# A change to a kernel

A Trainium2 kernel in raw Bass. Each change is traced through the code before it is run; then its result is given, and at the end why.

## The inputs

From the reference program:

~~~python
kernel_name = 'mk_dlrm_tower_d1_rec_r8_e28dc5'
~~~

The reference program's inputs, by name, type and shape:

~~~text
dense_ctx: float32 [512, 16]
ids: int32 [512, 39]
tbl_0: float32 [125000, 16]
tbl_1: float32 [12500, 16]
tbl_2: float32 [125000, 16]
tbl_3: float32 [125000, 16]
tbl_4: float32 [1250, 16]
tbl_5: float32 [125000, 16]
tbl_6: float32 [125000, 16]
tbl_7: float32 [12500, 16]
tbl_8: float32 [1250, 16]
tbl_9: float32 [125000, 16]
tbl_10: float32 [1000, 16]
tbl_11: float32 [1250, 16]
tbl_12: float32 [1250, 16]
tbl_13: float32 [1250, 16]
tbl_14: float32 [12500, 16]
tbl_15: float32 [12500, 16]
tbl_16: float32 [12500, 16]
tbl_17: float32 [1250, 16]
tbl_18: float32 [1000, 16]
tbl_19: float32 [12500, 16]
tbl_20: float32 [1000, 16]
tbl_21: float32 [1250, 16]
tbl_22: float32 [125000, 16]
tbl_23: float32 [125000, 16]
tbl_24: float32 [1000, 16]
tbl_25: float32 [1000, 16]
tbl_26: float32 [1000, 16]
tbl_27: float32 [12500, 16]
tbl_28: float32 [1000, 16]
tbl_29: float32 [12500, 16]
tbl_30: float32 [1250, 16]
tbl_31: float32 [1000, 16]
tbl_32: float32 [125000, 16]
tbl_33: float32 [1000, 16]
tbl_34: float32 [1250, 16]
tbl_35: float32 [12500, 16]
tbl_36: float32 [125000, 16]
tbl_37: float32 [1250, 16]
tbl_38: float32 [1000, 16]
W_top1: float32 [400, 512]
b_top1: float32 [512]
W_top2: float32 [512, 256]
b_top2: float32 [256]
W_top3: float32 [256, 1]
L0_rec_W0: float32 [128, 1521]
L0_rec_b0: float32 [128]
L0_rec_W1: float32 [128, 4992]
L0_rec_b1: float32 [128]
L0_rec_W2: float32 [128, 4992]
L0_rec_b2: float32 [128]
~~~

## The kernel

This version passes the check below. Parts that the changes do not touch are left out, as marked.

~~~python
from contextlib import ExitStack
import numpy as np
import concourse.bass as bass
from concourse import mybir
F32 = mybir.dt.float32
F32R = mybir.dt.float32r
BF16 = mybir.dt.bfloat16
I32 = mybir.dt.int32
ALU = mybir.AluOpType
ACT = mybir.ActivationFunctionType
AX = mybir.AxisListType
BATCH, FIELDS, DIM, HID = 512, 39, 16, 128
P = 128
TILE = 512
ROWS = TILE // DIM
# ... lines 16 to 21 stand in the diff
J_GROUP, K_GROUP = 8, 16
A_GROUPS = -(-FIELDS // J_GROUP)
B_GROUPS = HID // K_GROUP
PAIRS = A_GROUPS * B_GROUPS // 2
A_PAIRS = B_GROUPS // 2
RING, RING_LOW = 5, 4
SUB = TILE // P
SUB_ROWS = P // DIM
QUART = DIM // 4
TOP1, TOP2 = 512, 256
L2_ROWS = P
# ... lines 33 to 45 stand in the diff
        def sb(name, shape, dt=F32):
            return ctx.enter_context(nc.sbuf_tensor(name, shape, dt))
        def sem(name):
            return ctx.enter_context(nc.semaphore(name))
        idx = sb("idx", [P, BLOCKS, FIELDS], I32)
        emb = sb("emb", [P, 2, FIELDS * DIM])
# ... lines 52 to 75 stand in the diff
        selT_sb = sel_sb[:, SEL0 + SELA:SEL_COLUMNS]
        mask_sb = sb("mask_sb", [P, SUB_ROWS])
        eye_sb = sb("eye_sb", [P, P])
        bias_sb = sb("bias_sb", [P, 4])
# ... lines 80 to 96 stand in the diff
        top_flat = x1_rep[:].rearrange("p b c -> p (b c)")
# ... lines 98 to 104 stand in the diff
        h2 = h_flat[:, TOP1 // P * BATCH:(TOP1 + TOP2) // P * BATCH].rearrange("p (c n) -> p c n", c=TOP2 // P)
        bank = [ctx.enter_context(nc.psum_tensor(f"bank{i}", [P, TILE], F32)) for i in range(8)]
        bank_a, bank_s, bank_x1, bank_x2, bank_r2 = bank[0:2], bank[2:4], bank[4], [bank[5], bank[7]], bank[6]
        bank_h1, bank_l2 = [bank_x1, bank_x2[0], bank_r2, bank_a[0]], bank_a[1]
        bank_prep = [bank_r2, bank_x1]
# ... lines 110 to 117 stand in the diff
        high_ready = sem("high_ready")
        rest_ready = sem("rest_ready")
        mid_ready = sem("mid_ready")
        low_ready = sem("low_ready")
# ... lines 122 to 129 stand in the diff
        x1_pooled = sem("x1_pooled")
        a_ready = sem("a_ready")
        z_ready = sem("z_ready")
        z_high_ready = sem("z_high_ready")
        z_low_dve = sem("z_low_dve")
        z_low_pool = sem("z_low_pool")
        used = sem("used")
        x2_ready = sem("x2_ready")
        x2_pooled = sem("x2_pooled")
        x0_turned = sem("x0_turned")
        x2_turned = sem("x2_turned")
        diag_ready = sem("diag_ready")
        x2T_ready = sem("x2T_ready")
        g_done = sem("g_done")
        g_ready = sem("g_ready")
        l2_done = sem("l2_done")
        res2_ready = sem("res2_ready")
        h1_done, h1_ready, h2_done, h2_ready, y_done, y_ready = (
            sem(n) for n in ("h1_done", "h1_ready", "h2_done", "h2_ready", "y_done", "y_ready"))
        def wait(eng, semaphore, value):
            if not isinstance(value, int) or value > 0:
                eng.wait_ge(semaphore, value)
# ... lines 152 to 158 stand in the diff
                return (blk - 1) * per_block + low_count_in(who, 1, q, i)
            return low_count_in(who, blk, q, i)
# ... lines 161 to 167 stand in the diff
            i -= back
            if i < 0:
                i, q = i + PAIRS, q - 1
            if q < 0:
                if isinstance(blk, int) and blk == 0:
                    return None
                q += PER_BLOCK
# ... lines 175 to 184 stand in the diff
                return []
            return [(late, quarter, 4 * (blk + 1) + quarter)
                    for late, quarter in {0: [(1, 0)], 1: [(1, 1)], 2: [(0, 2), (1, 3)]}.get(q, [])]
        def has_next(blk, q):
            return not (isinstance(blk, int) and PER_BLOCK * blk + q == STEPS - 1)
        def is_step(blk, q, n):
            return isinstance(blk, int) and PER_BLOCK * blk + q == n
        def parity(blk):
            return blk % 2 if isinstance(blk, int) else blk * (-1) + 2
        def tile_columns(blk, q, at=0, size=TILE):
# ... lines 195 to 198 left out
        def next_block_columns(blk, quarter):
            half = (1 - parity(blk)) if isinstance(blk, int) else blk - 1
            cols = parts[:, bass.ds(half * (P * DIM), P * DIM)].rearrange("p (b d) -> p b d", d=DIM)
            return cols[:, :, QUART * quarter:QUART * (quarter + 1)]
        block = ctx.enter_context(nc.Block())
# ... lines 204 to 214 stand in the diff
                if isinstance(t, int) and t == 0:
                    sp.wait_ge(x1_ready, 1)
                for pair in range(A_PAIRS):
                    wait(sp, z_ready, PAIRS * (t - 1) + PAIRS - A_PAIRS + pair + 1 if has_tile_before(t) else 0)
                    for b in (2 * pair, 2 * pair + 1):
                        rows = x1[K_GROUP * b:K_GROUP * (b + 1), :]
                        sp.dma_start(x1_rep[:, b, :], rows.unsqueeze(1).to_broadcast([K_GROUP, J_GROUP, TILE])
                                     ).then_inc(x1_spread[pair], DMA_INC)
# ... lines 223 to 244 left out
        def _(pool):
            def gather(blk, f):
                pool.indirect_dma_start(emb[:, blk % 2, f * DIM:(f + 1) * DIM], None, tables[f],
                                        bass.IndirectOffsetOnAxis(ap=idx[:, blk, f:f + 1], axis=0)
                                        ).then_inc(gathered[blk], DMA_INC)
            def gather_next():
                blk, f = todo.pop(0)
                if f == 0:
                    pool.wait_ge(turned, 4 * (blk - 1))
                    wait(pool, gathered[blk], (blk - 2) * FIELDS * DMA_INC)
                gather(blk, f)
            pool.wait_ge(idx_in, DMA_INC)
            for b in range(2):
# ... lines 258 to 266 stand in the diff
                        pool.wait_ge(z_high_ready, PAIRS * step + i + 1)
# ... lines 268 to 274 stand in the diff
            def copy(dst, src):
# ... lines 276 to 284 stand in the diff
                    wait(act, parts_ready, number)
# ... lines 286 to 292 stand in the diff
                act.wait_ge(low_ready, number + 1)
                copy(cols[0:2 * FIELDS], part_mid[0:2 * FIELDS]).then_inc(mid_stacked, 1)
# ... lines 295 to 304 stand in the diff
                nc.scalar.activation(x1[:], bank_x1[:], ACT.Identity, bias=bias_sb[:, 0:1]).then_inc(x1_ready, 1)
            def diagonal(n):
                act.wait_ge(x0_turned, n)
# ... lines 308 to 333 stand in the diff
                nc.scalar.activation(res[:, 2, bass.ds(number * L2_ROWS, L2_ROWS)], src[:, 0:L2_ROWS], ACT.Identity,
                                     bias=bias_sb[:, 3:4]).then_inc(res2_ready, 1)
# ... lines 336 to 343 stand in the diff
                quarter_mid(m, first_rest[m], first_mid[m])
# ... lines 345 to 351 stand in the diff
                for q in range(PER_BLOCK):
                    n = PER_BLOCK * blk + q
                    t = n + 1
# ... lines 355 to 367 stand in the diff
                            if i == (5, 15)[late]:
                                quarter_high(number, bank_prep[late], part_high)
                            if i == (7, 17)[late]:
                                quarter_mid(number, rest, part_mid)
                            if i == (9, 19)[late]:
                                quarter_stack(blk, quarter, number)
# ... lines 374 to 382 stand in the diff
                        wait(act, used, PAIRS * n + i + 1 - RING)
                        copy(Z_high[:, i % RING, :], Z[:, i % RING, :]).then_inc(z_high_ready, 1)
            steps(0, emb[:, 1, :], gathered[1], FIELDS * DMA_INC)
            emb_flat = emb[:].rearrange("p a b -> p (a b)")
            with act.Fori(1, BLOCKS - 1) as blk:
                steps(blk, emb_flat[:, bass.ds((blk - 1) * (FIELDS * DIM), FIELDS * DIM)],
# ... lines 389 to 399 stand in the diff
                nc.scalar.activation(h1[:, m, :], bank_h1[m][:], ACT.Relu, bias=bt1_sb[:, m:m + 1]).then_inc(h1_ready, 1)
            for m in range(TOP2 // P):
                act.wait_ge(h2_done, m + 1)
                nc.scalar.activation(h2[:, m, :], bank_s[m][:], ACT.Relu, bias=bt2_sb[:, m:m + 1]).then_inc(h2_ready, 1)
            act.wait_ge(y_done, 1)
            copy(y_sb, bank_l2[0:1, :]).then_inc(y_ready, 1)
        @block.vector
# ... lines 407 to 439 stand in the diff
                dve.wait_ge(z_high_ready, PAIRS * n + i + 1)
                wait(dve, used, PAIRS * n + i + 1 - RING_LOW)
                nc.vector.tensor_tensor(Z_low[:, i % RING_LOW, :], Z[:, i % RING, :], Z_high[:, i % RING, :].bitcast(F32),
# ... lines 443 to 450 stand in the diff
            dve.wait_ge(gathered[0], FIELDS * DMA_INC)
            first_rows = emb[:, 0, :].rearrange("p (f d) -> p d f", d=DIM)
            for m in range(4):
                nc.vector.tensor_copy(first_stage[m], first_rows[:, QUART * m:QUART * (m + 1), :].unsqueeze(2)
                                      .to_broadcast([P, QUART, PARTS, FIELDS])).then_inc(first_staged, 1)
            for m in range(4):
                quarter_rest(m, bank[m], first_high[m], first_rest[m])
            for m in range(4):
                quarter_low(-1, m, m, first_rest[m], first_mid[m])
                dve.wait_ge(low_ready, m + 1)
                nc.vector.tensor_copy(next_block_columns(-1, m)[0:2 * FIELDS],
# ... lines 462 to 468 stand in the diff
                    n = PER_BLOCK * blk + q
                    t = n + 1
                    todo = preps(blk, q)
# ... lines 472 to 484 stand in the diff
                            if i == (9, 19)[late]:
                                quarter_low(blk, quarter, number, rest, part_mid)
                        a, b = i // A_PAIRS, 2 * (i % A_PAIRS)
                        if i % A_PAIRS == 0:
                            dve.wait_ge(a_ready, A_GROUPS * n + a + 1)
                        if i < A_PAIRS:
                            dve.wait_ge(x1_spread[i], 2 * DMA_INC * (n + 1))
# ... lines 492 to 494 left out
                        nc.vector.tensor_tensor(
                            Z[:, i % RING, :].rearrange("p (u c) -> p u c", u=2),
# ... lines 497 to 517 stand in the diff
            def turn_quarter(src, dst):
                for d in range(QUART):
                    last = nc.tensor.transpose(dst[0:STACK, P * d:P * (d + 1)],
                                               src[:, d].rearrange("p a f -> p (a f)"), eye_sb[:])
                last.then_inc(turned, 1)
# ... lines 523 to 536 stand in the diff
            def high_products(n, q, i):
                pe.wait_ge(z_high_ready, PAIRS * n + i + 1)
# ... lines 539 to 542 left out
            def low_products(at):
                blk, q, i = at
                wait_low(pe, blk, q, i)
                for u in range(2):
                    last = mm(bank_x2[q % 2][:], w1_high[:, 2 * i + u, :], Z_low[:, i % RING_LOW, u * TILE:(u + 1) * TILE],
                              start=False, stop=(i == PAIRS - 1 and u == 1))
                last.then_inc(used, 1)
            def turn_x0(blk, q):
                for s in range(SUB):
# ... lines 552 to 561 stand in the diff
                    pe.wait_ge(diag_ready, n)
# ... lines 563 to 569 stand in the diff
                    pe.wait_ge(g_ready, PER_BLOCK * SUB * (number + 1))
                    wait(pe, res2_ready, number)
                last = mm(dst[:, 0:L2_ROWS], w2_sb[:, j, :], G[:, j, :], start=(j == 0), stop=(j == FIELDS - 1))
# ... lines 573 to 593 stand in the diff
            pe.wait_ge(w2_in, DMA_INC)
            def turned_before(blk, q):
# ... lines 596 to 607 stand in the diff
                    t = n + 1
                    todo = preps(blk, q)
                    for i in range(PAIRS):
                        if has_next(blk, q):
# ... lines 612 to 631 stand in the diff
                                    pe.wait_ge(x1_ready, t + 1)
                                else:
                                    wait(pe, res2_ready, blk)
                                pe.wait_ge(stage_ready, number - 3)
                                turn_quarter(stage, bank_prep[late])
# ... lines 637 to 652 stand in the diff
                                for j in range(3 * i, min(3 * i + 3, FIELDS)):
                                    l2_product(blk - 1, j)
                        if i % A_PAIRS == 1:
                            a = i // A_PAIRS
                            if a + 2 < A_GROUPS or has_next(blk, q):
                                pe.wait_ge(z_ready, PAIRS * n + A_PAIRS * (a + 1))
# ... lines 659 to 667 left out
                        late = before(blk, q, i, 1)
                        if late is not None:
                            low_products(late)
            def top1(m, c, weights, start=False, stop=False):
                rows = P if c < 3 else DIM
                rhs = res[:, c, :] if c < 3 else dense_sb
                return mm(bank_h1[m][:], weights[0:rows, m * P:(m + 1) * P], rhs, start=start, stop=stop)
            def top1_early(m):
                pe.wait_ge(early_in, 3 * DMA_INC)
                pe.wait_ge(x1_pooled, STEPS)
                top1(m, 0, wt1_early[:, 0], start=True)
                top1(m, 3, wt1_early[:, 1])
            steps(0)
# ... lines 681 to 702 stand in the diff
            for c in range(TOP1 // P):
                pe.wait_ge(h1_ready, c + 1)
                for m in range(TOP2 // P):
                    last = mm(bank_s[m][:], wt2_sb[:, c, m * P:(m + 1) * P], h1[:, c, :], start=(c == 0), stop=(c == 3))
                    if c == TOP1 // P - 1:
                        last.then_inc(h2_done, 1)
            for c in range(TOP2 // P):
                pe.wait_ge(h2_ready, c + 1)
                last = mm(bank_l2[0:1, :], wt3_sb[:, c:c + 1], h2[:, c, :], start=(c == 0), stop=(c == 1))
            last.then_inc(y_done, 1)
def layouts(v):
    f = np.arange(FIELDS)
# ... lines 715 to 733 stand in the diff
            j = J_GROUP * a + p % J_GROUP
            if j < FIELDS:
                selA[[j, j + FIELDS, j + 2 * FIELDS], a, p] = 1
    selT = np.tile(np.eye(FIELDS, dtype=np.float32), (PARTS, 1))
    w1 = np.zeros((HID, A_GROUPS * J_GROUP, HID), np.float32)
    w1[:, :FIELDS] = v["L0_rec_W1"].reshape(HID, FIELDS, HID)
    w1 = w1.reshape(HID, A_GROUPS, J_GROUP, B_GROUPS, K_GROUP).transpose(4, 2, 1, 3, 0).reshape(P, -1)
# ... lines 741 to 747 stand in the diff
        "wt1": v["W_top1"],
        "wt2": v["W_top2"],
        "wt3": v["W_top3"].reshape(TOP2 // P, P).T,
# ... lines 751 to 757 stand in the diff
def kernel(**inputs):
# ... lines 759 to 771 left out
~~~

## The check

Each version is built for the chip and then run in the instruction-level simulator with its race detector on. The run must end, and the outputs must be finite and agree with the reference within bounds. A version can fail by a data race, a semaphore race, a deadlock, NaN or inf, wrong values, a read of memory that it has not written, or a refusal by the build. The simulator fills memory that was never written with NaN and refuses most reads of bytes that still belong to an earlier tile.

## Change 1, to the kernel above

~~~diff
--- before.py
+++ after.py
@@ -16,6 +16,7 @@
 STEPS = BATCH // ROWS
 BLOCKS = BATCH // P
 PER_BLOCK = STEPS // BLOCKS
+G_COLUMNS = FIELDS + 1
 PARTS = 3
 STACK = PARTS * FIELDS
 L0_TILES = 7
@@ -33,13 +34,16 @@
 LOW_LAG = 3
 DMA_INC = 16
 CONSTANTS = 7
-SEL0, SELA = (L0_TILES + 1) * STACK, A_GROUPS * P
+SEL0, SELA = L0_TILES * STACK, A_GROUPS * P
 SEL_COLUMNS = SEL0 + SELA + FIELDS
-def pool_doubles(block):
-    return 14 if block == BLOCKS - 1 else 12
-def takers(first_step, last_block):
-    n = 0 if first_step else pool_doubles(BLOCKS - 1 if last_block else 0)
-    return ["pool" if (i + 1) * n // PAIRS > i * n // PAIRS else "dve" for i in range(PAIRS)]
+MEMBERS = L0_TILES * FIELDS
+SQUARES = L0_TILES - 1
+POOL_DOUBLES = [9, 11, 11, 12] + 2 * [12, 13, 12, 12] + [15, 15, 15, 15]
+POOL_START = 6
+def takers(step):
+    first = POOL_START if step == 0 else 0
+    n, of = POOL_DOUBLES[step], PAIRS - first
+    return ["dve"] * first + ["pool" if (i + 1) * n // of > i * n // of else "dve" for i in range(of)]
 def build(nc, ids, tables, dense, w0a, w0b, w1, w2, wt1, wt2, wt3, bias, bt1, bt2, selections, mask, eye, out):
     ctx = ExitStack()
     with ctx:
@@ -52,24 +56,27 @@
         parts = sb("parts", [STACK, 2 * P * DIM], BF16)
         w1_high = sb("w1_high", [P, A_GROUPS * B_GROUPS, HID], F32R)
         w1_low = sb("w1_low", [P, A_GROUPS * B_GROUPS, HID], F32R)
-        w0_sb = sb("w0_sb", [STACK, L0_TILES, HID])
+        w0_high = sb("w0_high", [STACK, L0_TILES, HID], F32R)
+        w0_low = sb("w0_low", [STACK, L0_TILES, HID], F32R)
         w2_sb = sb("w2_sb", [P, FIELDS, HID])
         Z = sb("Z", [P, RING, 2 * TILE])
         Z_high = sb("Z_high", [P, RING, 2 * TILE], F32R)
         Z_low = sb("Z_low", [P, RING_LOW, 2 * TILE], F32R)
-        z0 = sb("z0", [STACK, 2, TILE])
-        x0_rep = sb("x0_rep", [STACK, TILE])
+        z0_odd = sb("z0_odd", [STACK, TILE])
+        z0_high = sb("z0_high", [STACK, 2, TILE], F32R)
+        z0_low = sb("z0_low", [STACK, 2, TILE], F32R)
         x1 = sb("x1", [P, TILE])
         x1_rep = sb("x1_rep", [P, B_GROUPS, TILE])
-        x2 = sb("x2", [P, 2, TILE])
+        x2 = sb("x2", [P, TILE])
         x2T = sb("x2T", [P, SUB, P])
-        x0_diag = sb("x0_diag", [P, SUB, SUB_ROWS, FIELDS])
-        G = sb("G", [P, FIELDS, L2_ROWS])
+        x0_diag = sb("x0_diag", [P, SUB, SUB_ROWS, G_COLUMNS])
+        G = sb("G", [P, G_COLUMNS, L2_ROWS])
         res = sb("res", [P, 3, BATCH])
-        stage = sb("stage", [P, QUART, PARTS, FIELDS])
+        prep_sb = sb("prep_sb", [P, P * QUART])
+        stage = prep_sb[:, 0:QUART * PARTS * FIELDS].rearrange("p (d a f) -> p d a f", d=QUART, a=PARTS)
+        rest = prep_sb[0:STACK, :].rearrange("p (b d) -> p b d", d=QUART)
         part_high = sb("part_high", [STACK, P, QUART], BF16)
         part_mid = sb("part_mid", [STACK, P, QUART], BF16)
-        rest = sb("rest", [STACK, P, QUART])
         sel_sb = sb("sel_sb", [STACK, SEL_COLUMNS], BF16)
         sel0_sb = sel_sb[:, 0:SEL0].rearrange("p (t m) -> p t m", m=STACK)
         selA_sb = sel_sb[:, SEL0:SEL0 + SELA].rearrange("p (a m) -> p a m", m=P)
@@ -80,17 +87,21 @@
         bt1_sb = sb("bt1_sb", [P, TOP1 // P])
         bt2_sb = sb("bt2_sb", [P, TOP2 // P])
         wt3_sb = sb("wt3_sb", [P, TOP2 // P])
+        z0 = [x2T[:].rearrange("p a b -> p (a b)")[0:STACK, :], z0_odd[:]]
         w1_stage = Z[:].rearrange("p r c -> p (r c)")[:, 0:A_GROUPS * B_GROUPS * HID]
-        sel_stage = G[:].rearrange("p j b -> p (j b)")[0:STACK, 0:SEL_COLUMNS]
-        w0b_stage = x0_diag[:].rearrange("p s b j -> p (s b j)")[0:STACK, 0:L0_TILES * HID]
+        setup_flat = G[:].rearrange("p j b -> p (j b)")[0:STACK]
+        sel_stage = setup_flat[:, 0:SEL_COLUMNS]
+        members = setup_flat[:, SEL_COLUMNS:SEL_COLUMNS + MEMBERS].rearrange("p (t f) -> p t f", f=FIELDS)
+        sel_end = SEL_COLUMNS + MEMBERS
+        w0_stage, w0b_stage = (setup_flat[:, sel_end + n * L0_TILES * HID:sel_end + (n + 1) * L0_TILES * HID]
+                               for n in range(2))
         first = x1_rep[:].rearrange("p b c -> p (b c)").rearrange("p (m c) -> p m c", m=4)
         HALF = P * QUART // 2
         def as_quarter(ap):
             return ap.rearrange("p (b d) -> p b d", d=QUART)
         first_stage = [ap[:, 0:QUART * PARTS * FIELDS].rearrange("p (d a f) -> p d a f", d=QUART, a=PARTS) for ap in
-                       (x1[:], x2[:, 0, :], x2[:, 1, :], x2T[:].rearrange("p a b -> p (a b)"))]
-        def as_quarter_flat(tile):
-            return tile[:].rearrange("p b d -> p (b d)")
+                       (x1[:], x2[:], x2T[:].rearrange("p a b -> p (a b)"),
+                        G[:].rearrange("p j b -> p (j b)")[:, G_COLUMNS * L2_ROWS - TILE:])]
         first_rest = [as_quarter(first[0:STACK, m, 0:P * QUART]) for m in range(4)]
         first_high = [as_quarter(first[0:STACK, m, 2 * HALF:3 * HALF].bitcast(BF16)) for m in range(4)]
         first_mid = [as_quarter(first[0:STACK, m, 3 * HALF:4 * HALF].bitcast(BF16)) for m in range(4)]
@@ -98,7 +109,7 @@
         wt1_sb = top_flat[:, 0:2 * TOP1].rearrange("p (c n) -> p c n", c=2)
         wt2_sb = top_flat[:, 2 * TOP1:2 * TOP1 + TOP1 // P * TOP2].rearrange("p (c n) -> p c n", c=TOP1 // P)
         wt1_early = emb[:].rearrange("p a b -> p (a b)")[:, 0:2 * TOP1].rearrange("p (c n) -> p c n", c=2)
-        dense_sb = as_quarter_flat(rest)[0:DIM, :]
+        dense_sb = prep_sb[0:DIM, :]
         h_flat = Z[:].rearrange("p r c -> p (r c)")
         h1 = h_flat[:, 0:TOP1 // P * BATCH].rearrange("p (c n) -> p c n", c=TOP1 // P)
         y_sb = h_flat[0:1, (TOP1 + TOP2) // P * BATCH:((TOP1 + TOP2) // P + 1) * BATCH]
@@ -110,8 +121,10 @@
         idx_in, w1_in, w0_in, w0b_in, w2_in = (sem(n) for n in ("idx_in", "w1_in", "w0_in", "w0b_in", "w2_in"))
         const_in, early_in, top_in, y_out = (sem(n) for n in ("const_in", "early_in", "top_in", "y_out"))
         gathered = [sem("gathered0"), sem("gathered1")] + [sem("gathered_later")] * (BLOCKS - 2)
-        w1_high_ready, w1_low_ready, w0_ready, bias_ready, sel_ready = (
-            sem(n) for n in ("w1_high_ready", "w1_low_ready", "w0_ready", "bias_ready", "sel_ready"))
+        w1_high_ready, w1_low_ready, w0_summed, w0_ready, w0_high_ready, w0_low_ready, bias_ready, sel_ready = (
+            sem(n) for n in ("w1_high_ready", "w1_low_ready", "w0_summed", "w0_ready", "w0_high_ready",
+                             "w0_low_ready", "bias_ready", "sel_ready"))
+        taken_off = sem("taken_off")
         stage_ready = sem("stage_ready")
         first_staged = sem("first_staged")
         turned = sem("turned")
@@ -122,8 +135,10 @@
         mid_stacked = sem("mid_stacked")
         parts_ready = sem("parts_ready")
         l0_spread = sem("l0_spread")
-        x0_rep_ready = sem("x0_rep_ready")
         z0_ready = sem("z0_ready")
+        z0_high_ready = sem("z0_high_ready")
+        z0_low_ready = sem("z0_low_ready")
+        l0_high_done = sem("l0_high_done")
         l0_done = sem("l0_done")
         x1_ready = sem("x1_ready")
         x1_spread = [sem(f"x1_spread{i}") for i in range(A_PAIRS)]
@@ -152,7 +167,7 @@
         def part_wait(eng):
             eng.wait_ge(const_in, CONSTANTS * DMA_INC)
         def taker(blk, q, i):
-            return takers(isinstance(blk, int) and blk == 0 and q == 0, isinstance(blk, int) and blk == BLOCKS - 1)[i]
+            return takers(PER_BLOCK * (blk if isinstance(blk, int) else 1) + q)[i]
         def low_count(who, blk, q, i):
             if not isinstance(blk, int):
                 per_block = low_count(who, 2, 0, -1) - low_count(who, 1, 0, -1)
@@ -161,7 +176,7 @@
         def low_count_in(who, blk, q, i):
             n = 0
             for step in range(PER_BLOCK * blk + q + 1):
-                kinds = takers(step == 0, step // PER_BLOCK == BLOCKS - 1)
+                kinds = takers(step)
                 n += sum(k == who for k in (kinds if step < PER_BLOCK * blk + q else kinds[:i + 1]))
             return n
         def before(blk, q, i, back):
@@ -175,10 +190,7 @@
                 blk = blk - 1
             return blk, q, i
         def wait_low(eng, blk, q, i):
-            if isinstance(blk, int):
-                who = takers(blk == 0 and q == 0, blk == BLOCKS - 1)[i]
-            else:
-                who = takers(False, False)[i]
+            who = taker(blk, q, i)
             eng.wait_ge(z_low_pool if who == "pool" else z_low_dve, low_count(who, blk, q, i))
         def preps(blk, q):
             if isinstance(blk, int) and blk == BLOCKS - 1:
@@ -204,11 +216,11 @@
         @block.sync
         def _(sp):
             sp.dma_start(idx[:], ids).then_inc(idx_in, DMA_INC)
-            for dst, src in ((eye_sb[:], eye), (sel_stage, selections), (mask_sb[:], mask),
+            for dst, src in ((eye_sb[:], eye), (setup_flat[:, 0:sel_end], selections), (mask_sb[:], mask),
                              (bias_sb[:, 0:3], bias), (bt1_sb[:], bt1), (bt2_sb[:], bt2), (wt3_sb[:], wt3)):
                 sp.dma_start(dst, src).then_inc(const_in, DMA_INC)
             sp.dma_start(w1_stage, w1).then_inc(w1_in, DMA_INC)
-            sp.dma_start(w0_sb[:], w0a).then_inc(w0_in, DMA_INC)
+            sp.dma_start(w0_stage, w0a).then_inc(w0_in, DMA_INC)
             sp.dma_start(w0b_stage, w0b).then_inc(w0b_in, DMA_INC)
             sp.dma_start(w2_sb[:], w2).then_inc(w2_in, DMA_INC)
             def spread_x1(t):
@@ -258,9 +270,7 @@
                 for f in range(FIELDS):
                     gather(b, f)
             todo = [(b, f) for b in range(2, BLOCKS) for f in range(FIELDS)]
-            for _ in range(20):
-                gather_next()
-            for step in range(1, STEPS):
+            for step in range(STEPS):
                 blk, q = divmod(step, PER_BLOCK)
                 for i in range(PAIRS):
                     if taker(blk, q, i) == "pool":
@@ -268,7 +278,7 @@
                         wait(pool, used, PAIRS * step + i + 1 - RING_LOW)
                         pool.tensor_tensor(Z_low[:, i % RING_LOW, :], Z[:, i % RING, :],
                                            Z_high[:, i % RING, :].bitcast(F32), ALU.subtract).then_inc(z_low_pool, 1)
-                    if todo and (i % 2 == 0 if step < 3 else i % 5 in (0, 2)):
+                    if todo and step > 0 and i % 5 in ((0, 2, 4) if step < 4 else (0, 2)):
                         gather_next()
         @block.scalar
         def _(act):
@@ -276,9 +286,9 @@
                 return nc.scalar.copy(dst, src)
             def stage_quarter(rows, quarter, number):
                 part_wait(act)
-                wait(act, turned, number)
+                wait(act, low_ready, number)
                 src = rows.rearrange("p (f d) -> p d f", d=DIM)[:, QUART * quarter:QUART * (quarter + 1), :]
-                copy(stage[:], src.unsqueeze(2).to_broadcast([P, QUART, PARTS, FIELDS])).then_inc(stage_ready, 1)
+                copy(stage, src.unsqueeze(2).to_broadcast([P, QUART, PARTS, FIELDS])).then_inc(stage_ready, 1)
             def quarter_high(number, src, dst):
                 act.wait_ge(turned, number + 1)
                 if dst is part_high:
@@ -286,7 +296,7 @@
                 copy(dst[:], src[0:STACK, :].rearrange("p (d b) -> p b d", d=QUART)).then_inc(high_ready, 1)
             def quarter_mid(number, src, dst):
                 act.wait_ge(rest_ready, number + 1)
-                copy(dst[:], src[:]).then_inc(mid_ready, 1)
+                copy(dst[:], src).then_inc(mid_ready, 1)
             def quarter_stack(blk, quarter, number):
                 cols = next_block_columns(blk, quarter)
                 part_wait(act)
@@ -295,10 +305,16 @@
                 part_wait(act)
                 act.wait_ge(mid_stacked, number + 1)
                 copy(cols[0:FIELDS], part_high[0:FIELDS]).then_inc(parts_ready, 1)
-            def evacuate_x0_rep(t):
-                act.wait_ge(l0_spread, (L0_TILES + 1) * t + 1)
-                wait(act, z0_ready, L0_TILES * t)
-                copy(x0_rep[:], bank_s[0][0:STACK, :]).then_inc(x0_rep_ready, 1)
+            def square(t, k):
+                z = z0[k % 2]
+                if k == 0:
+                    wait(act, g_done, SUB * (t - 2))
+                act.wait_ge(l0_spread, L0_TILES * t + k + 1)
+                wait(act, z0_low_ready, L0_TILES * t + max(k - 1, 0))
+                nc.scalar.activation(z, bank_s[k % 2][0:STACK, :], ACT.Square).then_inc(z0_ready, 1)
+                act.wait_ge(z0_ready, L0_TILES * t + k + 1)
+                wait(act, l0_high_done, L0_TILES * t + max(k - 1, 0))
+                copy(z0_high[:, k % 2, :], z).then_inc(z0_high_ready, 1)
             def evacuate_x1(t):
                 act.wait_ge(l0_done, L0_TILES * (t + 1))
                 wait(act, x1_pooled, t)
@@ -308,26 +324,31 @@
                 wait(act, g_done, SUB * (n - 1))
                 x0_cols = bank_s[0][:, 0:SUB * FIELDS].rearrange("p (s j) -> p s j", j=FIELDS)
                 for b in range(SUB_ROWS):
-                    last = nc.scalar.activation(x0_diag[:, :, b, :], x0_cols, ACT.Copy, scale=mask_sb[:, b:b + 1])
+                    last = nc.scalar.activation(x0_diag[:, :, b, 0:FIELDS], x0_cols, ACT.Copy, scale=mask_sb[:, b:b + 1])
                 last.then_inc(diag_ready, 1)
-            def evacuate_x2(n, parity):
+            def evacuate_x2(n, q):
                 act.wait_ge(used, PAIRS * n)
-                wait(act, x2_turned, n - 2)
-                wait(act, x2_pooled, n - 2)
-                nc.scalar.activation(x2[:, parity, :], bank_x2[parity][:], ACT.Identity,
+                wait(act, x2_turned, n - 1)
+                nc.scalar.activation(x2[:], bank_x2[q % 2][:], ACT.Identity,
                                      bias=bias_sb[:, 1:2]).then_inc(x2_ready, 1)
-            def evacuate_x2T(n):
+            def evacuate_x2T(n, squares_done):
                 act.wait_ge(x2_turned, n)
                 wait(act, g_done, SUB * (n - 1))
+                wait(act, z0_low_ready, squares_done)
                 copy(x2T[:].rearrange("p a b -> p (a b)"), bank_s[1][:]).then_inc(x2T_ready, 1)
             def evacuate_g(n, tile, sub, blocks_done):
                 act.wait_ge(g_done, SUB * (n - 1) + sub + 1)
                 if tile == 0 and sub == 0:
                     wait(act, l2_done, blocks_done)
+                    wait(act, x2_pooled, blocks_done)
                 at = ROWS * tile + SUB_ROWS * sub
                 copy(G[:, :, at:at + SUB_ROWS].rearrange("p j b -> p b j"),
-                     bank_s[sub % 2][:, 0:SUB_ROWS * FIELDS].rearrange("p (b j) -> p b j", j=FIELDS)
+                     bank_s[sub % 2][:, 0:SUB_ROWS * G_COLUMNS].rearrange("p (b j) -> p b j", j=G_COLUMNS)
                      ).then_inc(g_ready, 1)
+            def keep_pooled_x2(number):
+                part_wait(act)
+                act.wait_ge(g_ready, PER_BLOCK * SUB * (number + 1))
+                copy(res[:, 1, bass.ds(number * P, P)], G[:, FIELDS, :]).then_inc(x2_pooled, 1)
             def evacuate_res2(number, src=bank_r2):
                 part_wait(act)
                 act.wait_ge(l2_done, number + 1)
@@ -336,8 +357,11 @@
             act.wait_ge(const_in, CONSTANTS * DMA_INC)
             nc.scalar.mul(bias_sb[:, 3:4], bias_sb[:, 2:3], float(DIM)).then_inc(bias_ready, 1)
             copy(sel_sb[:], sel_stage).then_inc(sel_ready, 1)
+            copy(x0_diag[:, :, :, FIELDS], mask_sb[:].unsqueeze(1).to_broadcast([P, SUB, SUB_ROWS]))
             act.wait_ge(w1_in, DMA_INC)
             copy(w1_high[:].rearrange("p t h -> p (t h)"), w1_stage).then_inc(w1_high_ready, 1)
+            act.wait_ge(w0_ready, 1)
+            copy(w0_high[:].rearrange("p t h -> p (t h)"), w0_stage).then_inc(w0_high_ready, 1)
             for m in range(4):
                 quarter_high(m, bank[m], first_high[m])
             for m in range(4):
@@ -345,7 +369,8 @@
             for m in range(4):
                 act.wait_ge(mid_stacked, m + 1)
                 copy(next_block_columns(-1, m)[0:FIELDS], first_high[m][0:FIELDS]).then_inc(parts_ready, 1)
-            evacuate_x0_rep(0)
+            for k in range(L0_TILES):
+                square(0, k)
             evacuate_x1(0)
             act.wait_ge(bias_ready, 1)
             def steps(blk, next_rows=None, next_gathered=None, next_count=None):
@@ -355,13 +380,14 @@
                     todo = preps(blk, q)
                     for i in range(PAIRS):
                         if i == 4 and not is_step(blk, q, 0):
-                            evacuate_x2(n, (q - 1) % 2)
-                        if i == 3 and has_next(blk, q):
-                            evacuate_x0_rep(t)
-                        if i == 12 and has_next(blk, q):
+                            evacuate_x2(n, q - 1)
+                        for k in range(L0_TILES):
+                            if i == 4 + k and has_next(blk, q):
+                                square(t, k)
+                        if i == 13 and has_next(blk, q):
                             evacuate_x1(t)
                         for late, quarter, number in todo:
-                            if i == (0, 9)[late]:
+                            if i == (0, 11)[late]:
                                 if quarter == 0:
                                     act.wait_ge(next_gathered, next_count)
                                 stage_quarter(next_rows, quarter, number)
@@ -374,9 +400,12 @@
                         if not is_step(blk, q, 0):
                             if i == 13:
                                 diagonal(n)
-                                evacuate_x2T(n)
-                            if q == 1 and i == 16 and not is_step(blk, q, 1):
-                                evacuate_res2(blk - 1)
+                                evacuate_x2T(n, L0_TILES * (t + 1 if has_next(blk, q) else STEPS))
+                            if q == 1 and not is_step(blk, q, 1):
+                                if i == 14:
+                                    keep_pooled_x2(blk - 1)
+                                if i == 16:
+                                    evacuate_res2(blk - 1)
                             if i >= 16:
                                 evacuate_g(n, (q - 1) % PER_BLOCK, i - 16, blk)
                         act.wait_ge(z_ready, PAIRS * n + i + 1)
@@ -389,11 +418,12 @@
                       gathered[2], blk * (FIELDS * DMA_INC))
             steps(BLOCKS - 1)
             n = STEPS
-            evacuate_x2(n, (n - 1) % 2)
+            evacuate_x2(n, n - 1)
             diagonal(n)
-            evacuate_x2T(n)
+            evacuate_x2T(n, L0_TILES * STEPS)
             for sub in range(SUB):
                 evacuate_g(n, PER_BLOCK - 1, sub, 0)
+            keep_pooled_x2(BLOCKS - 1)
             evacuate_res2(BLOCKS - 1, bank_l2)
             for m in range(TOP1 // P):
                 act.wait_ge(h1_done, m + 1)
@@ -407,33 +437,24 @@
         def _(dve):
             def quarter_rest(number, src, high, dst):
                 dve.wait_ge(high_ready, number + 1)
-                if dst is rest:
-                    wait(dve, low_ready, number)
-                nc.vector.tensor_tensor(dst[:], src[0:STACK, :].rearrange("p (d b) -> p b d", d=QUART), high[:],
+                nc.vector.tensor_tensor(dst, src[0:STACK, :].rearrange("p (d b) -> p b d", d=QUART), high[:],
                                         ALU.subtract).then_inc(rest_ready, 1)
             def quarter_low(blk, quarter, number, src, mid):
                 cols = next_block_columns(blk, quarter)
                 dve.wait_ge(mid_ready, number + 1)
                 if quarter == 0 and not (isinstance(blk, int) and blk <= 0):
                     dve.wait_ge(x0_turned, PER_BLOCK * blk)
-                nc.vector.tensor_tensor(cols, src[:], mid[:], ALU.subtract).then_inc(low_ready, 1)
-            def l0_pairs(t, t_parity, k):
-                if k == 0:
-                    dve.wait_ge(x0_rep_ready, t + 1)
-                dve.wait_ge(l0_spread, (L0_TILES + 1) * t + k + 2)
-                wait(dve, l0_done, L0_TILES * t + k - 1)
-                nc.vector.tensor_tensor(z0[:, (t_parity + k) % 2, :], bank_s[(k + 1) % 2][0:STACK, :], x0_rep[:],
-                                        ALU.mult).then_inc(z0_ready, 1)
+                nc.vector.tensor_tensor(cols, src, mid[:], ALU.subtract).then_inc(low_ready, 1)
+            def l0_low(t, k):
+                wait(dve, l0_done, L0_TILES * t + max(k - 1, 0))
+                dve.wait_ge(z0_high_ready, L0_TILES * t + k + 1)
+                nc.vector.tensor_tensor(z0_low[:, k % 2, :], z0[k % 2], z0_high[:, k % 2, :].bitcast(F32),
+                                        ALU.subtract).then_inc(z0_low_ready, 1)
             def pool_x1(t):
                 part_wait(dve)
                 dve.wait_ge(x1_ready, t + 1)
                 nc.vector.reduce_sum(res[:, 0, bass.ds(t * ROWS, ROWS)],
                                      x1[:].rearrange("p (b d) -> p b d", d=DIM), AX.X).then_inc(x1_pooled, 1)
-            def pool_x2(n, parity):
-                part_wait(dve)
-                dve.wait_ge(x2_ready, n)
-                nc.vector.reduce_sum(res[:, 1, bass.ds((n - 1) * ROWS, ROWS)],
-                                     x2[:, parity, :].rearrange("p (b d) -> p b d", d=DIM), AX.X).then_inc(x2_pooled, 1)
             def low_part(at):
                 blk, q, i = at
                 n = PER_BLOCK * blk + q
@@ -443,8 +464,15 @@
                                         ALU.subtract).then_inc(z_low_dve, 1)
             dve.wait_ge(w0_in, DMA_INC)
             dve.wait_ge(w0b_in, DMA_INC)
-            w0_flat = w0_sb[:].rearrange("p t h -> p (t h)")
-            nc.vector.tensor_tensor(w0_flat, w0_flat, w0b_stage, ALU.add).then_inc(w0_ready, 1)
+            nc.vector.tensor_tensor(w0_stage, w0_stage, w0b_stage, ALU.add).then_inc(w0_summed, 1)
+            dve.wait_ge(w0_summed, 1)
+            nc.vector.tensor_scalar(w0_stage, w0_stage, 0.5, None, ALU.mult).then_inc(w0_summed, 1)
+            dve.wait_ge(taken_off, 1)
+            squares = w0_stage[0:FIELDS, SQUARES * HID:(SQUARES + 1) * HID]
+            nc.vector.tensor_tensor(squares, squares, bank_x1[0:FIELDS, 0:HID], ALU.subtract).then_inc(w0_ready, 1)
+            dve.wait_ge(w0_high_ready, 1)
+            nc.vector.tensor_tensor(w0_low[:].rearrange("p t h -> p (t h)"), w0_stage,
+                                    w0_high[:].rearrange("p t h -> p (t h)").bitcast(F32), ALU.subtract).then_inc(w0_low_ready, 1)
             dve.wait_ge(w1_high_ready, 1)
             nc.vector.tensor_tensor(w1_low[:].rearrange("p t h -> p (t h)"), w1_stage,
                                     w1_high[:].rearrange("p t h -> p (t h)").bitcast(F32), ALU.subtract).then_inc(w1_low_ready, 1)
@@ -462,7 +490,7 @@
                                       first_mid[m][0:2 * FIELDS]).then_inc(mid_stacked, 1)
             dve.wait_ge(const_in, CONSTANTS * DMA_INC)
             for k in range(L0_TILES):
-                l0_pairs(0, 0, k)
+                l0_low(0, k)
             pool_x1(0)
             def steps(blk):
                 for q in range(PER_BLOCK):
@@ -472,13 +500,10 @@
                     for i in range(PAIRS):
                         if has_next(blk, q):
                             for k in range(L0_TILES):
-                                if i == 5 + k:
-                                    l0_pairs(t, (q + 1) % 2, k)
-                            if i == 14:
+                                if i == 6 + k:
+                                    l0_low(t, k)
+                            if i == 15:
                                 pool_x1(t)
-                        if not is_step(blk, q, 0):
-                            if i == 9:
-                                pool_x2(n, (q - 1) % 2)
                         for late, quarter, number in todo:
                             if i == (6, 16)[late]:
                                 quarter_rest(number, bank_prep[late], part_high, rest)
@@ -497,21 +522,15 @@
                             bank_a[(q + a) % 2][:].unsqueeze(1).to_broadcast([P, 2, TILE]),
                             x1_rep[:, b:b + 2, :], ALU.mult).then_inc(z_ready, 1)
                         due = before(blk, q, i, LOW_LAG)
-                        if due is not None and taker_at(due) == "dve":
+                        if due is not None and taker(*due) == "dve":
                             low_part(due)
-            def taker_at(at):
-                blk, q, i = at
-                if isinstance(blk, int):
-                    return takers(blk == 0 and q == 0, blk == BLOCKS - 1)[i]
-                return takers(False, False)[i]
             steps(0)
             with dve.Fori(1, BLOCKS - 1) as blk:
                 steps(blk)
             steps(BLOCKS - 1)
             for i in range(PAIRS - LOW_LAG, PAIRS):
-                if taker_at((BLOCKS - 1, PER_BLOCK - 1, i)) == "dve":
+                if taker(BLOCKS - 1, PER_BLOCK - 1, i) == "dve":
                     low_part((BLOCKS - 1, PER_BLOCK - 1, i))
-            pool_x2(STEPS, (STEPS - 1) % 2)
         @block.tensor
         def _(pe):
             mm = nc.tensor.matmul
@@ -523,14 +542,19 @@
             def l0_select(blk, q, k):
                 mm(bank_s[k % 2][0:STACK, :], sel0_sb[:, k, :], tile_columns(blk, q),
                    start=True, stop=True).then_inc(l0_spread, 1)
-            def l0_product(t, t_parity, k, rest_needed=None):
-                pe.wait_ge(z0_ready, L0_TILES * t + k + 1)
+            def l0_high(t, k, rest_needed=None):
                 if k == 0:
                     wait(pe, x1_ready, t)
                     if rest_needed is not None:
                         pe.wait_ge(rest_ready, rest_needed)
-                mm(bank_x1[:], w0_sb[:, k, :], z0[:, (t_parity + k) % 2, :],
-                   start=(k == 0), stop=(k == L0_TILES - 1)).then_inc(l0_done, 1)
+                pe.wait_ge(z0_high_ready, L0_TILES * t + k + 1)
+                mm(bank_x1[:], w0_low[:, k, :], z0_high[:, k % 2, :], start=(k == 0), stop=False)
+                mm(bank_x1[:], w0_high[:, k, :], z0_high[:, k % 2, :],
+                   start=False, stop=False).then_inc(l0_high_done, 1)
+            def l0_low(t, k):
+                pe.wait_ge(z0_low_ready, L0_TILES * t + k + 1)
+                mm(bank_x1[:], w0_high[:, k, :], z0_low[:, k % 2, :],
+                   start=False, stop=(k == L0_TILES - 1)).then_inc(l0_done, 1)
             def select_fields(blk, q, a):
                 mm(bank_a[(q + a) % 2][:], selA_sb[:, a, :], tile_columns(blk, q),
                    start=True, stop=True).then_inc(a_ready, 1)
@@ -552,10 +576,10 @@
                     last = mm(bank_s[0][:, s * FIELDS:(s + 1) * FIELDS], tile_columns(blk, q - 1, s * P, P),
                               selT_sb[:], start=True, stop=True)
                 last.then_inc(x0_turned, 1)
-            def turn_x2(n, parity):
+            def turn_x2(n):
                 pe.wait_ge(x2_ready, n)
                 for s in range(SUB):
-                    last = nc.tensor.transpose(bank_s[1][:, s * P:(s + 1) * P], x2[:, parity, s * P:(s + 1) * P], eye_sb[:])
+                    last = nc.tensor.transpose(bank_s[1][:, s * P:(s + 1) * P], x2[:, s * P:(s + 1) * P], eye_sb[:])
                 last.then_inc(x2_turned, 1)
             def g_product(n, sub):
                 if sub == 0:
@@ -563,7 +587,7 @@
                     pe.wait_ge(x2T_ready, n)
                 if sub >= 2:
                     pe.wait_ge(g_ready, SUB * (n - 1) + sub - 1)
-                mm(bank_s[sub % 2][:, 0:SUB_ROWS * FIELDS], x2T[:, sub, :],
+                mm(bank_s[sub % 2][:, 0:SUB_ROWS * G_COLUMNS], x2T[:, sub, :],
                    x0_diag[:, sub].rearrange("p b j -> p (b j)"), start=True, stop=True).then_inc(g_done, 1)
             def l2_product(number, j, dst=bank_r2):
                 if j == 0:
@@ -573,21 +597,28 @@
                 if j == FIELDS - 1:
                     last.then_inc(l2_done, 1)
             pe.wait_ge(const_in, CONSTANTS * DMA_INC)
+            pe.wait_ge(w0_summed, 2)
+            for k in range(L0_TILES):
+                last = mm(bank_x1[0:FIELDS, 0:HID], members[:, k, :], w0_stage[:, k * HID:(k + 1) * HID],
+                          start=(k == 0), stop=(k == L0_TILES - 1))
+            last.then_inc(taken_off, 1)
             for m in range(4):
                 pe.wait_ge(first_staged, m + 1)
                 turn_quarter(first_stage[m], bank[m])
             pe.wait_ge(parts_ready, 4)
             pe.wait_ge(sel_ready, 1)
-            pe.wait_ge(w0_ready, 1)
-            for k in range(L0_TILES + 1):
-                if k >= 3:
-                    pe.wait_ge(z0_ready, k - 2)
-                elif k == 2:
-                    pe.wait_ge(x0_rep_ready, 1)
+            pe.wait_ge(w0_low_ready, 1)
+            for k in range(L0_TILES):
+                if k >= 2:
+                    pe.wait_ge(z0_ready, k - 1)
                 l0_select(0, 0, k)
+                if k >= 1:
+                    l0_high(0, k - 1)
                 if k >= 2:
-                    l0_product(0, 0, k - 2)
-            l0_product(0, 0, L0_TILES - 1)
+                    l0_low(0, k - 2)
+            l0_high(0, L0_TILES - 1)
+            for k in range(L0_TILES - 2, L0_TILES):
+                l0_low(0, k)
             for a in range(2):
                 select_fields(0, 0, a)
             pe.wait_ge(w1_low_ready, 1)
@@ -596,12 +627,12 @@
                 if q == 0 or (isinstance(blk, int) and blk == BLOCKS - 1):
                     return None
                 return 4 * (blk + 1) + (1, 2, 4)[q - 1]
-            def free_of_step_before(blk, q, back):
+            def free_of_step_before(blk, q, b):
                 n = PER_BLOCK * blk + q
                 if is_step(blk, q, 0) or is_step(blk, q, 1):
-                    pe.wait_ge(z0_ready, L0_TILES * (n + 1) + 1 - back)
+                    pe.wait_ge(z0_ready, L0_TILES * (n + 1) - b)
                 else:
-                    pe.wait_ge(g_ready, SUB * (n - 1) + 1 - back)
+                    pe.wait_ge(g_ready, SUB * (n - 1) - 1 + b)
             def steps(blk):
                 for q in range(PER_BLOCK):
                     n = PER_BLOCK * blk + q
@@ -612,20 +643,18 @@
                             if i == 0:
                                 if q == PER_BLOCK - 1:
                                     pe.wait_ge(parts_ready, t + 4)
-                                free_of_step_before(blk, q, 2)
+                                free_of_step_before(blk, q, 0)
                                 l0_select(blk, q + 1, 0)
                                 free_of_step_before(blk, q, 1)
                                 l0_select(blk, q + 1, 1)
                             for k in range(L0_TILES):
                                 if i == 2 + k:
-                                    l0_product(t, (q + 1) % 2, k, turned_before(blk, q))
-                            for k in range(2, L0_TILES + 1):
-                                if i == k - 1:
-                                    if k == 2:
-                                        pe.wait_ge(x0_rep_ready, t + 1)
-                                    else:
-                                        pe.wait_ge(z0_ready, L0_TILES * t + k - 2)
-                                    l0_select(blk, q + 1, k)
+                                    if k + 2 < L0_TILES:
+                                        pe.wait_ge(z0_ready, L0_TILES * t + k + 1)
+                                        l0_select(blk, q + 1, k + 2)
+                                    l0_high(t, k, turned_before(blk, q))
+                                if i == 3 + k:
+                                    l0_low(t, k)
                         for late, quarter, number in todo:
                             if i == (1, 11)[late]:
                                 if late:
@@ -637,16 +666,16 @@
                         if not is_step(blk, q, 0):
                             if i == 9:
                                 if has_next(blk, q):
-                                    pe.wait_ge(z0_ready, L0_TILES * t + 6)
+                                    pe.wait_ge(z0_ready, L0_TILES * t + L0_TILES)
                                 else:
-                                    free_of_step_before(blk, q, 2)
+                                    free_of_step_before(blk, q, 0)
                                 turn_x0(blk, q)
                             if i == 10:
                                 if has_next(blk, q):
-                                    pe.wait_ge(z0_ready, L0_TILES * t + 7)
+                                    pe.wait_ge(z0_ready, L0_TILES * t + L0_TILES - 1)
                                 else:
                                     free_of_step_before(blk, q, 1)
-                                turn_x2(n, (q - 1) % 2)
+                                turn_x2(n)
                             if 13 <= i < 13 + SUB:
                                 g_product(n, i - 13)
                             if q == 1 and not is_step(blk, q, 1):
@@ -681,22 +710,21 @@
             with pe.Fori(1, BLOCKS - 1) as blk:
                 steps(blk)
             steps(BLOCKS - 1)
-            free_of_step_before(BLOCKS, 0, 2)
+            free_of_step_before(BLOCKS, 0, 0)
             turn_x0(BLOCKS, 0)
             low_products((BLOCKS - 1, PER_BLOCK - 1, PAIRS - 1))
             free_of_step_before(BLOCKS, 0, 1)
             pe.wait_ge(z_ready, PAIRS * STEPS)
             top1_early(3)
-            turn_x2(STEPS, (STEPS - 1) % 2)
+            turn_x2(STEPS)
             pe.wait_ge(top_in, 2 * DMA_INC)
-            pe.wait_ge(x2_pooled, STEPS)
-            for m in range(3):
-                top1(m, 1, wt1_sb[:, 0])
             for sub in range(SUB):
                 g_product(STEPS, sub)
-            top1(3, 1, wt1_sb[:, 0])
             for j in range(FIELDS):
                 l2_product(BLOCKS - 1, j, bank_l2)
+            pe.wait_ge(x2_pooled, BLOCKS)
+            for m in range(TOP1 // P):
+                top1(m, 1, wt1_sb[:, 0])
             pe.wait_ge(res2_ready, BLOCKS)
             for m in range(TOP1 // P):
                 top1(m, 2, wt1_sb[:, 1], stop=True).then_inc(h1_done, 1)
@@ -715,19 +743,19 @@
     w0 = v["L0_rec_W0"].reshape(HID, FIELDS, FIELDS)
     w0a = np.zeros((STACK, L0_TILES, HID), np.float32)
     w0b = np.zeros((STACK, L0_TILES, HID), np.float32)
-    sel0 = np.zeros((STACK, L0_TILES + 1, STACK), np.float32)
-    for part in range(PARTS):
-        for rep in range(PARTS):
-            sel0[part * FIELDS + f, 0, rep * FIELDS + f] = 1
-    shifts = list(range(1, FIELDS // 2 + 1)) + [0]
+    sel0 = np.zeros((STACK, L0_TILES, STACK), np.float32)
+    members = np.zeros((STACK, L0_TILES, FIELDS), np.float32)
+    shifts = list(range(1, FIELDS // 2)) + [0, FIELDS // 2]
     for n, shift in enumerate(shifts):
         tile, rep = divmod(n, PARTS)
         g = (f + shift) % FIELDS
         w0a[rep * FIELDS + f, tile] = w0[:, f, g].T
-        if shift:
-            w0b[rep * FIELDS + f, tile] = w0[:, g, f].T
-        for part in range(PARTS):
-            sel0[part * FIELDS + g, tile + 1, rep * FIELDS + f] = 1
+        w0b[rep * FIELDS + f, tile] = w0[:, g, f].T
+        for field in (f, g):
+            for part in range(PARTS):
+                sel0[part * FIELDS + field, tile, rep * FIELDS + f] = 1
+            if shift:
+                members[rep * FIELDS + f, tile, field] = 1
     selA = np.zeros((STACK, A_GROUPS, P), np.float32)
     for a in range(A_GROUPS):
         for p in range(P):
@@ -741,7 +769,7 @@
     return {
         "ids": v["ids"].reshape(BLOCKS, P, FIELDS).transpose(1, 0, 2),
         "dense": v["dense_ctx"].T,
-        "w0a": w0a,
+        "w0a": w0a.reshape(STACK, -1),
         "w0b": w0b.reshape(STACK, -1),
         "w1": w1,
         "w2": v["L0_rec_W2"].reshape(HID, FIELDS, HID).transpose(2, 1, 0),
@@ -751,7 +779,8 @@
         "bias": np.stack([v["L0_rec_b0"], v["L0_rec_b1"], v["L0_rec_b2"]], axis=1),
         "bt1": v["b_top1"].reshape(TOP1 // P, P).T,
         "bt2": v["b_top2"].reshape(TOP2 // P, P).T,
-        "selections": np.concatenate([sel0.reshape(STACK, -1), selA.reshape(STACK, -1), selT], axis=1),
+        "selections": np.concatenate([sel0.reshape(STACK, -1), selA.reshape(STACK, -1), selT,
+                                      members.reshape(STACK, -1)], axis=1),
         "mask": np.repeat(np.eye(SUB_ROWS, dtype=np.float32), DIM, axis=0),
         "eye": np.eye(P, dtype=np.float32),
     }
~~~

### Trace

1. Hunks in order.
 - Constants: `G_COLUMNS` = 40, `SEL0` = 7·117, a per-step table `POOL_DOUBLES`, and `takers(step)`.
 - Buffers: `w0_high`/`w0_low`, `z0_odd`, `z0_high`/`z0_low`, a single `x2`, wider `x0_diag` and `G`, and `prep_sb` shared by `stage` and `rest`. `z0[0]` lies in `x2T`, and the setup stages lie in `G`.
 - Semaphores: `w0_summed`, `taken_off`, `z0_high_ready`, `z0_low_ready`, `l0_high_done`. `x0_rep_ready` goes, and `x2_pooled` now counts blocks.
 - Sync queue: setup DMAs go into `G`.
 - Pool: the 20 gathers ahead of the loop go, step 0 joins the loop, and the gather rate changes.
 - Scalar: `square`, `keep_pooled_x2`, new slots.
 - Vector: `l0_low`, the setup of w0, no `pool_x2`.
 - PE: `l0_high`/`l0_low`, the `members` product in `bank_x1`, new waits on `bank_s`.
 - Layouts: pairs become squares of sums, and `members` is added.

2. Derived numbers: ROWS = 32, STEPS = 16, BLOCKS = 4, PER_BLOCK = 4, PAIRS = 20, A_PAIRS = 4, SUB = 4. `SEL_COLUMNS` = 819 + 640 + 39 = 1498, `sel_end` = 1771, and the w0 stages end at 3563. `first_stage[3]` starts at 5120 − 512 = 4608. The setup regions in `G` are therefore disjoint.

3. Is the algebra right? x_f·x_g = ((x_f+x_g)² − x_f² − x_g²)/2. `shifts` is 1..18, 0, 19, so shift 0 has index 18, which is tile 6, rep 0. `squares` takes partitions 0:39 of tile 6, which is that place. The 0.5 on w_ff + w_ff restores w_ff. `members` leaves shift 0 out. The product in `bank_x1` waits for `w0_summed` 2, and the subtraction waits for `taken_off`. The subtraction has only one PSUM input, which is legal: the Trainium skill's PSUM page allows at most one for VectorE. This closes.

4. Can `square` overwrite a live buffer? `z0[0]` is `x2T`, and `wait(act, g_done, SUB * (t - 2))` covers products up to step n−1 when t = n+1. In the other direction, `evacuate_x2T` waits for `z0_low_ready` 7(t+1). `z0_high[k%2]` has two readers, covered by `l0_high_done` and `z0_low_ready` at 7t+k−1. `z0_low` is covered by `l0_done`. All are ordered.

5. `bank_s` reuse: `turn_x0` needs bank 0, last read by k = 6, and waits for 7t+7. `turn_x2` needs bank 1, last read by k = 5, and waits for 7t+6. `free_of_step_before` gives 4(n−1)−1 for bank 0 (sub 2) and 4(n−1) for bank 1 (sub 3). The counts match.

6. `stage` and `rest` share bytes. The next stage waits for `low_ready` at `number`, after the last read of `rest`. The write of `rest` waits for `high_ready`, which follows `turned`. Ordered.

7. Pooled x2: the mask column is written once by scalar, and `diagonal` touches only `0:FIELDS`. `keep_pooled_x2(blk-1)` at q = 1, i = 14 waits for `g_ready` 16·blk, reached at q = 0. `evacuate_g` at i = 16 waits for `x2_pooled` = blk, just incremented. No fault here.

8. Low counts: per block the pool takes 12+13+12+12 = 49 in blocks 1 and 2. A symbolic `blk - 1` with q = 3 uses the entry at step 7, which is 12; for blk = 1 the real entry is step 3, also 12. The count works out, so `wait_low` is consistent.

9. Is the gather supply in time? `todo` holds blocks 2 and 3, 2·39 = 78 entries, all on `gathered_later`. The only issuing line left for them is `if todo and step > 0 and i % 5 in ((0, 2, 4) if step < 4 else (0, 2))`. Steps 1 to 3 issue 12 each (i = 0,2,4,5,7,9,10,12,14,15,17,19), making 36. Later steps issue 8 each (i = 0,2,5,7,10,12,15,17).

10. Demand: `stage_quarter` for quarter 0 is at q = 0 with late = 1, from `{0: [(1, 0)], ...}`. Scalar reaches it at `i == (0, 11)[late]`, so i = 11, after `act.wait_ge(next_gathered, next_count)`. In the loop the count is `blk * (FIELDS * DMA_INC)`.
 - For blk = 1 (step 4): 39 gathers. Pool has 36, then i = 0, 2, 5 make 39. Taker ops up to i = 5 need `z_high_ready` up to i = 5, which scalar gives before its i = 11, and `used` up to 81, which PE gives at its i = 1. Met. The gather at i = 7 opens block 3 and waits for `turned` 8, which block 0's steps have supplied.
 - For blk = 2 (step 8): 78 gathers. After step 7 the count is 36 + 4·8 = 68.

11. Can pool issue the last ten while scalar stands at step 8, i = 11? Step 8 itself offers eight, and the ninth and tenth fall in step 9 at i = 0 and 2. Before each op the pool waits `pool.wait_ge(z_high_ready, PAIRS * step + i + 1)`. For step 8, `POOL_DOUBLES[8]` = 12. At i = 11, 12·12//20 = 7 and 11·12//20 = 6, so i = 11 belongs to the pool. It needs `z_high_ready` 172.

12. Scalar increments that at i = 11 only after the `todo` loop: `stage_quarter` precedes `act.wait_ge(z_ready, ...)` and `copy(Z_high...)` in the same trip. So scalar waits for 1248 on `gathered_later`, while pool has issued 68 + 5 (i = 0,2,5,7,10) = 73, at most 1168, and waits for scalar. Neither can move. The former schedule had 20 + 10 + 10 + 5·8 = 80 slots by the end of step 7, which covered 78.

13. Could another path deliver those gathers? The indirect DMAs come only from `gather`, which is called for blocks 0 and 1 and from `gather_next`. The loop over `range(STEPS)` is plain Python and issues in order on one queue. Nothing else raises this semaphore in the printed lines.

14. Remaining places: PE at i = 9 waits for scalar's square 6 (i = 10) and vector's `l0_low` 6 (i = 12). Those need `used` only up to index 6 or so, which PE has finished, so no further cycle shows. Sync lines 223 to 244 are left out and not guessed at.

15. Weighing: the memory orders checked in steps 4 to 7 close, and the algebra holds. The cycle of steps 10 to 12 rests on fixed counts and arises on every schedule, at step 8. The forecast is a hang between scalar and pool, with vector and PE stopping behind them.

Verdict before the run: it deadlocks (chance of passing: 4 in 100).

### Result

The version deadlocked.

~~~text
DeadlockException: Deadlock detected!
simulate(): machine quiescent with 5 timeline(s) still parked — deadlock:
  Core 0: PL waits for ACT, ACT waits for PL.
  The program has branches, so an instruction said to be still to come may never run.
  Core 0: PL is stuck at I-1024 (EventSemaphore, just before kernel.py:279): z_high_ready (Sem144) is 171 and must be >= 172. ACT I-1983 (TensorCopy, kernel.py:286) adds 1 on each pass of its loop, and ACT is stuck in that loop at I-2111; 159 more instructions would add to it.
  Core 0: ACT is stuck at I-2111 (EventSemaphore, just before kernel.py:286): gathered_later (Sem111) is 1168 and must be >= 1248. PL I-1028 (DMACopy, kernel.py:259) would add 16, but comes 3 instructions after I-1024, where PL is stuck; 4 more instructions would add to it.
  Core 0: SP is stuck at I-133 (DMACopy, kernel.py:233): z_ready (Sem143) is 175 and must be >= 177. DVE I-3991 (TensorTensor, kernel.py:520) adds 1 on each pass of its loop, and DVE is stuck in that loop at I-8971; 159 more instructions would add to it.
  Core 0: DVE is stuck at I-8971 (FusedRegOps, just before kernel.py:456): x1_ready (Sem136) is 9 and must be >= 10. ACT I-2142 (Activation, kernel.py:321) adds 1 on each pass of its loop, and ACT is stuck in that loop at I-2111; 6 more instructions would add to it.
  Core 0: PE is stuck at I-8998 (FusedRegOps, just before kernel.py:539): x1_ready (Sem136) is 9 and must be >= 10. ACT I-2142 (Activation, kernel.py:321) adds 1 on each pass of its loop, and ACT is stuck in that loop at I-2111; 6 more instructions would add to it.
~~~

## Trying a fix

Steps 9 to 12 found this fault. The message matches them: `gathered_later` at 1168 is 73 gathers against 78 for 1248, and `z_high_ready` at 171 against 172 is step 8, i = 11. A repair must issue the last five before that pool subtraction; a longer dense phase of the gather line does so.

~~~diff
--- before.py
+++ after.py
@@ -279,5 +279,5 @@
                         pool.tensor_tensor(Z_low[:, i % RING_LOW, :], Z[:, i % RING, :],
                                            Z_high[:, i % RING, :].bitcast(F32), ALU.subtract).then_inc(z_low_pool, 1)
-                    if todo and step > 0 and i % 5 in ((0, 2, 4) if step < 4 else (0, 2)):
+                    if todo and step > 0 and i % 5 in ((0, 2, 4) if step < 7 else (0, 2)):
                         gather_next()
         @block.scalar
~~~

Steps 1 to 6 now issue 12 gathers each, 72 in all, and step 7 issues the other six by i = 12. All 78 precede step 8, so scalar's wait for 1248 no longer depends on its own later copy. The 40th gather moves to step 4, i = 5; its wait for `turned` 8 was supplied in step 2. The main risk is a second fault in the last block or tail, which the hang hid. Chance of passing: 87 in 100.

The patched version passed the check.

The run confirms that the cycle is gone and that no hidden second fault showed; a chip did not run it. The patch cures the fault and adds no wait. It gives up only the thinner issue rate in steps 4 to 6. "A repair must issue the last five" is too strong: moving scalar's staging past the last gather, at step 9, i = 2, could also break the cycle. No other printed place needs mending.

## Why change 1 failed

An engine's queue is in order, so every gather that a consumer waits for has to stand ahead of any wait that this consumer satisfies later. The rule comes from the code's counts and the message. Before the change, the 20 gathers ahead of the loop kept the supply above the demand. A chip would hang as well (not run): the Trainium skill's page on hangs lists unsatisfiable semaphore waits as a cause.

The trace in hindsight. Steps 10 to 12 decided it, on the count of slots and on scalar's copy standing behind its own wait. The recount confirms step 9's 36 and step 12's 80 earlier slots. The result settles the doubt of step 13: no other path delivered the missing gathers. Step 14 left the unprinted sync lines unjudged; the message shows SP parked behind the same pair. The closures of steps 4 to 7 past step 8 were untested by the first run; the patched version ran to the end and passed the check with them in place.

To carry over. When a change removes prefetches or thins their issue rate in an in-order queue, sum the issues up to the consumer's wait and check whether the remaining ones sit behind a wait which that consumer must satisfy, directly or through another engine.
